# A change to a kernel

A Trainium2 kernel in raw Bass. Each change is traced through the code before it is run; then its result is given, and at the end why.

## The inputs

From the reference program:

~~~python
kernel_name = 'mk_xattn_ffn_d2_seqx_r4_72fc23'
~~~

The reference program's inputs, by name, type and shape:

~~~text
x: float32 [4, 512, 256]
ctx_1024: float32 [4, 512, 256]
L0_xattn_Wq: float32 [256, 256]
L0_xattn_bq: float32 [256]
L0_xattn_Wk: float32 [256, 256]
L0_xattn_bk: float32 [256]
L0_xattn_Wv: float32 [256, 256]
L0_xattn_bv: float32 [256]
L0_xattn_Wo: float32 [256, 256]
L0_xattn_bo: float32 [256]
L0_ffn_W_up: float32 [1024, 256]
L0_ffn_W_down: float32 [256, 1024]
L0_ffn_W_q: float32 [512, 256]
L0_ffn_keys: float32 [4, 64, 2, 64]
L0_ffn_down_embed: float32 [1024, 256]
L0_ffn_up_embed: float32 [1024, 256]
L1_xattn_Wq: float32 [256, 256]
L1_xattn_Wk: float32 [256, 256]
L1_xattn_Wv: float32 [256, 256]
L1_ffn_ln_gamma: float32 [256]
L1_ffn_ln_beta: float32 [256]
L1_ffn_gate_w: float32 [8, 256]
L1_ffn_w1: float32 [8, 512, 256]
L1_ffn_w2: float32 [8, 256, 512]
~~~

## The kernel

This version passes the check below. Parts that the changes do not touch are left out, as marked.

~~~python
from collections import Counter, namedtuple
from contextlib import ExitStack
import numpy as np
import concourse.bass as bass
from concourse import mybir
ALU = mybir.AluOpType
ACT = mybir.ActivationFunctionType
AX = mybir.AxisListType.X
F32 = mybir.dt.float32
F32R = mybir.dt.float32r
F16 = mybir.dt.float16
U32 = mybir.dt.uint32
P = 128
B, T, D = 4, 512, 256
TT, KC = T // P, D // P
H, DH = 16, 16
HG = 4
NG = H // HG
NU = NG * TT
NPAIR = H // 2
SCALE = DH ** -0.5
BIAS, UNITS = 0.1, 10
HALF = 64
BROW = 3 * DH
NB = 2 * TT
# ... lines 26 to 35 stand in the diff
NE = 1024
EC = NE // P
RH, NK, RD = 4, 64, 64
NX = NE // NK
YK = NK // 2
DELTA = 2.0 ** -22
NTL = B * TT
FRONT, YBANK = 6, 7
RING, KEEP = 3, (3, 3, 2, 3)
ME, MF = 8, 512
MC = MF // P
# ... lines 47 to 54 left out
TAB = {"expert": (0, ME), "upto": (ME, (ME - 1) * ME), "tile": (ME + (ME - 1) * ME, NTILE)}
# ... lines 56 to 59 left out
def shape_constants():
# ... lines 61 to 76 left out
    low = np.stack([(i % HALF) // DH == part for part in (1, 2)], 1).astype(np.float32)
# ... lines 78 to 80 left out
        at, n = TAB[name]
        tab[:, at:at + n] = value
    put("expert", e)
    put("upto", (e[None, :] <= e[:-1, None]).reshape(-1))
    put("tile", np.arange(NTILE))
    put("row", i[:, None])
    put("base", CAP * e)
    put("token", P * np.arange(B * TT)[None, :] + i[:, None])
    return {
        "c_tab": tab, "c_before": (i[:, None] < i[None, :]).astype(np.float16),
        "c_ident": np.eye(P, dtype=np.float32),
        "c_dist": np.abs(i[:, None] - i[None, :]).astype(np.float32),
# ... lines 93 to 99 stand in the diff
PREPARE = {**halves(-21, "k"), **halves(-17, "q"), **halves(-13, "v")}
PREPARE[-21] += (("xt", 0, None),)
PREPARE[-20] += (("xt", 1, None),)
PREPARE_SECOND = whole({-16: ("k", 0), -15: ("k", 1), -14: ("xt", 0), -13: ("xt", 1), -12: ("q", 0), -11: ("q", 1), -10: ("v", 0), -9: ("v", 1)})
FINISH = {**whole({20: ("on", 0), 21: ("on", 1)}), **halves(23, "wo")}
FINISH_2 = {**whole({20: ("on", 0), 21: ("on", 1)}), **halves(22, "wo")}
FINISH_LAST = whole({21: ("on", 0), 22: ("on", 1), 23: ("wo", 0), 24: ("wo", 1)})
ROUTE = whole({23: ("gt", 0), 24: ("gt", 1), 25: ("gl", 0), 31: ("rk", 0)})
ROUTE_LAST = whole({25: ("gt", 0), 26: ("gt", 1), 27: ("gl", 0), 31: ("rk", 0)})
# ... lines 109 to 115 stand in the diff
BUSY = {LASTU + 5: 2, LASTU + 13: 3}
STEPS = (range(-HG, LASTU + 9), range(-HG, LASTU + 18))
PREPARE_1 = whole({-18: ("k", 0), -17: ("k", 1), -14: ("xt", 0), -13: ("xt", 1), -12: ("q", 0), -11: ("q", 1), -10: ("v", 0), -9: ("v", 1)})
PREPARED = ((None, PREPARE_1, PREPARE, PREPARE), (None, PREPARE_SECOND, PREPARE, PREPARE))
STACKS = (None, 10, 12, 12)
NEXT_CTX = ((2, -9), (-HG, -9))
# ... lines 122 to 127 stand in the diff
            nonlocal n, rounded
# ... lines 129 to 144 stand in the diff
            add("first", kind, 0, i)
        for U in STEPS[L]:
            steps.setdefault(U, [])
            extra = []
            for b in range(B):
                prepare = PREPARED[L][b]
                if b and U - NU * b in prepare:
                    extra += [(kind, b, i, half) for kind, i, half in prepare[U - NU * b]]
                extra += [(kind, b, i, half) for kind, i, half in CLOSED[L][b].get(U - NU * b, ())]
            if L == 0 and U in START:
                extra.append((START[U][0], 0, START[U][1], None))
# ... lines 156 to 164 stand in the diff
            if U == -1:
                if L == 0:
                    add(U, "v", 0, 0)
                add(U, "m", 0, 0)
                if L == 0:
                    add(U, "v", 0, 1)
            if U == 2:
                add(U, "m", 0, 1)
# ... lines 173 to 179 stand in the diff
        if 0 <= s - 3 < NTL:
            order += [("at", s - 3, 0), ("at", s - 3, 1)]
        if s + 2 < NTL:
            order.append(("sim", s + 2, 0))
        if s % 2 and (s + 3) // 2 < NTL // 2:
            order.append(("xt", (s + 3) // 2, 0))
        if s in (13, 14):
            order.append(("k", 0, s - 13))
        if s == 15:
            order += [("v", 0, 0), ("v", 0, 1), ("cx", 0, 0), ("cx", 0, 1), ("q", 0, 0), ("q", 0, 1)]
        if 2 <= s + 1 < NTL:
# ... lines 191 to 208 left out
def build(nc, a, out):
    ctx = ExitStack()
    with ctx:
        sb = lambda name, shape, dt=F32: ctx.enter_context(nc.sbuf_tensor(name, shape, dt))
        sem = lambda name: ctx.enter_context(nc.semaphore(name))
# ... lines 214 to 238 left out
        negmax = sb("negmax", [P, 2, HG * TT])
        m_sb = sb("m_sb", [HG * TT, 2, P], F32R)
        rec = sb("rec", [P, TT, HG])
# ... lines 242 to 258 left out
        eb = lambda name, shape, dt=F32: early.enter_context(nc.sbuf_tensor(name, shape, dt))
        sq = eb("sq", [P, NPAIR, T], F32R)
        sk = eb("sk", [P, NPAIR, T], F32R)
# ... lines 262 to 271 left out
        with ExitStack() as first:
            wst = first.enter_context(nc.sbuf_tensor("wst", [P, 2, EW], F32R))
# ... lines 274 to 346 left out
        ff1s = [half_of(sq, i).rearrange("p (k n) -> p k n", k=KC) for i in range(2)]
        downs = [half_of(sk, i).rearrange("p (k n) -> p k n", k=KC) for i in range(2)]
        wst_hl = [wst[:, i].rearrange("p (w i n) -> p w i n", w=2, i=2) for i in range(2)]
        raw = [moe_w[:, i].rearrange("p (w n) -> p w n", w=2) for i in range(2)]
        col = lambda name: tab[:, TAB[name][0]:sum(TAB[name])]
        st_rows = pt[:, 0:2, :]
        st_dist = pt[:, 3, 0:P]
        st_wq = wst[0:RD, 1, 0:8 * D].bitcast(F32).rearrange("p (a d) -> p a d", d=D)
        st_keys = wst[0:RD, 1, 8 * D:8 * D + RH * 2 * NK].bitcast(F32)
        wret_full = wst[:, 1, 2560:2560 + KC * RH * 2 * NK].rearrange("p (k n) -> p k n", k=KC).bitcast(F32)
        bo_full = wk[1][:, 0, :]
        bv_wide = last_up[:].rearrange("p (k m) -> p k m", k=KC)
        wfirst = wst[:, 0, 0:4 * KC * P].bitcast(F32).rearrange("p (w k e n) -> p w k e n", w=2, k=KC, e=2)
        bfirst = wst[:, 0, 3072:3080].bitcast(F32).rearrange("p (w i e) -> p w i e", w=2, i=2)
        low_rows = wst[:, 0, 3080:3082].bitcast(F32)
# ... lines 362 to 368 stand in the diff
        order4 = ring_order()
        pair_of = lambda item: ps[:, 2 + 2 * (pairs[item] % 2):4 + 2 * (pairs[item] % 2), :].rearrange("p a t -> p (a t)")
        s_x = [sem(f"x_in{b}") for b in range(B)]
        s_ctx = [sem(f"ctx_in{i}") for i in range(2)]
        s_wk = sem("key_weights_in"); s_wqk = sem("query_weights_in"); s_w = sem("weights_in"); s_late = sem("late_weights_in"); s_ci = sem("consts_in")
        s_selin = sem("selector_in"); s_sel = sem("selector_ready")
        s_conv = sem("consts_ready"); s_ms = sem("memsets_done"); s_fps = sem("first_pairs_psum"); s_fpl = sem("first_pairs_high"); s_fp = sem("first_pairs_stacked"); s_fb = sem("first_pairs_bias_in"); s_wf = sem("first_weights_arranged")
        s_wrl = sem("wret_split"); s_gi = sem("gate_weights_scaled"); s_wr = sem("ret_weights_in"); s_dk = sem("first_key_rows_written"); s_rows_in = sem("row_patterns_in"); s_crow = sem("const_rows_ready"); s_crowp = sem("const_rows_ready_later"); s_one = sem("one_row_ready"); s_rowin = sem("one_rows_in")
        s_bo_bc = sem("bo_ready"); s_va0 = sem("v_pads_ready")
        s_lnv = sem("ln_var"); s_lnd = sem("ln_sd"); s_rstd = sem("ln_rstd"); s_ln = sem("ln_out"); s_ln0 = sem("ln_out_first")
        s_job = sem("job_psum"); s_jd = sem("job_emptied_dve"); s_ja = sem("job_emptied_act")
        s_hi = sem("qk_high"); s_dw = sem("rows_written"); s_ld = [sem(f"stack_in{g}") for g in range(NG)]
        s_mr = [sem(f"max_rows_in{i}") for i in range(2)]
        s_st = sem("scoresT_psum"); s_e = sem("probs_ready")
# ... lines 383 to 390 left out
        s_bh = sem("first_tiles_high"); s_v1 = sem("ln1_seed"); s_r1 = sem("ln1_rstd"); s_cn = sem("first_norm_out"); s_v2 = sem("ln2_seed"); s_r2 = sem("ln2_rstd")
# ... lines 392 to 406 left out
        x_split = lambda p: (s_jd, at[0, "nx", 0, p].done) if p < 2 else (s_xsl, p - 1)
        t_split = lambda n: (s_jd, at[0, "nt", 0, n].done) if n < 2 else (s_tl, n - 1)
        kcut = lambda w: w.rearrange("(k p) n -> p k n", p=P)
        rows_out = lambda n: 128 * n - 64
        tokens_of = lambda job: slice(0, T) if job.half is None else slice(T // 2 * job.half, T // 2 * (job.half + 1))
# ... lines 412 to 414 left out
        def _(sp):
            def load_ctx(L, b):
                if L == 0 and b >= 2:
                    sp.wait_ge(s_job, at[0, "v", b - 2, 1].n + 1)
                if L == 1 and b < 2:
                    sp.wait_ge(s_job, at[0, "v", b + 2, 1].n + 1)
                if L == 1 and b == 2:
                    sp.wait_ge(s_front, front["v", 0, 1] + 1)
                if L == 1 and b == 3:
                    sp.wait_ge(s_job, at[1, "v", 1, 1].n + 1)
                sp.dma_start(ctxT[:, b % 2], kcut(a["ctx"][b])).then_inc(s_ctx[b % 2], 16)
            def write_rows(L, b, kind, s):
# ... lines 427 to 429 left out
                else:
                    sp.wait_ge(s_jd, at[L, kind, b, s].done)
                dst = rows[L, b, j].rearrange("l p t -> p l t")
                alone, both = (0, slice(1, 3)) if kind == "k" else (2, slice(0, 2))
# ... lines 434 to 436 left out
            def load_stacks(L, b, g):
                if b:
                    sp.wait_ge(s_st, 2 * (LASTU * L + NU * (b - 1) + 4 * g + 3) + 2)
                if g == 0:
                    sp.wait_ge(s_dw, rows_out(B * L + b + 1))
                for s in range(2):
                    stack(L, b, g, s, sq)
                    stack(L, b, g, s, sk)
            def stack(L, b, g, s, dst):
                src = rows[L, b, s if dst is sq else 2 + s].rearrange("l (i e) t -> (l i) e t", e=NPAIR)
                sp.dma_start(dst[HALF * s:HALF * s + BROW, 2 * g:2 * g + 2, :].bitcast(F32), src[:, 2 * g:2 * g + 2, :]).then_inc(s_ld[g], 16)
            def load_max(L, b, g):
                n = NG * (B * L + b) + g
                sp.wait_ge(s_jd, at[L, "m", b, g].done)
                for s in range(2):
                    sp.dma_start(sq[HALF * s + MROW[L]:HALF * s + MROW[L] + 1, 2 * g:2 * g + 2, :].bitcast(F32),
                                 m_sb[8 * s:8 * s + 8, n % 2, :].bitcast(F32)).then_inc(s_mr[n % 2], 16)
            def first_rows():
# ... lines 455 to 459 left out
                for s in range(2):
                    sp.dma_start(sk[HALF * s + MROW[1]:HALF * s + MROW[1] + 1, :, :].bitcast(F32),
                                 one_row[0:1, 0, :].bitcast(F32).unsqueeze(1).broadcast_to([1, NPAIR, T])).then_inc(s_rowin, 16)
                for g in range(NG):
                    for s in range(2):
                        stack(1, 0, g, s, sk)
# ... lines 466 to 469 left out
                for g in range(NG):
                    for s in range(2):
                        stack(1, 0, g, s, sq)
            def attention(L):
                for U in STEPS[L]:
                    for b in range(B):
                        u = U - NU * b
# ... lines 477 to 479 left out
                        for kind, i, half in prepare.get(u - 1, ()) if b else ():
# ... lines 481 to 489 left out
            for s in range(2):
                sp.dma_start(st_rows[HALF * s + BROW:HALF * s + BROW + NB + 1], a["c_rows"]).then_inc(s_rows_in, 16)
# ... lines 492 to 498 left out
            for dst, src in ((st_wq, a["w_ret"].rearrange("(a n) d -> n a d", n=RD)), (st_keys, a["keys"].rearrange("n h p k -> n (h p k)"))):
# ... lines 500 to 506 left out
            for s in range(2):
                stack(0, 0, 1, s, sk)
            sp.wait_ge(s_dw, rows_out(1))
            for s in range(2):
                stack(0, 0, 1, s, sq)
            load_max(0, 0, 0)
            sp.wait_ge(s_crowp, 4)
            for g in range(2, NG):
                for s in range(2):
                    stack(0, 0, g, s, sk)
                    stack(0, 0, g, s, sq)
# ... lines 518 to 528 left out
            sp.wait_ge(s_st, 4 * LASTU)
            sp.wait_ge(s_pv, 2 * LASTU)
# ... lines 531 to 552 left out
        def _(pool):
# ... lines 554 to 576 left out
            def wret_low(k):
                pool.wait_ge(s_ja, at[0, "wr", 0, k].done)
                pool.tensor_tensor(wret[:, 1, k, :], wret_full[:, k, :], wret[:, 0, k, :].bitcast(F32), ALU.subtract).then_inc(s_wrl, 1)
            def bias_out():
                pool.wait_ge(s_ja, at[0, "gb", 0, 0].done)
                pool.tensor_tensor(bo_bc[:], bo_full, bo_bc[:], ALU.add).then_inc(s_bo_bc, 1)
            def norm(L, b, blocks=range(TT)):
# ... lines 584 to 587 left out
                else:
                    pool.wait_ge(s_job, at[L, "xt", b - 1, 1].n + 1)
# ... lines 590 to 601 left out
            for pairs_of in (slice(2, 4), slice(4, NPAIR)):
                for i, dst in enumerate((sk, sq)):
# ... lines 604 to 640 left out
            def near_bias(U):
                c = U % TT
                for half in range(2):
                    pool.wait_ge(s_e, 2 * U + half + 1)
# ... lines 645 to 658 left out
            for U in range(LASTU):
# ... lines 660 to 783 left out
            for U in STEPS[1]:
                if U >= 6 and U % 4 == 2 and U - 6 < LASTU - 4:
                    b, g = divmod((U - 6) // 4, NG)
                    cols = slice(64 * g, 64 * g + 64)
                    pool.wait_ge(s_jd, at[1, "ot", b, g].done)
# ... lines 789 to 791 left out
                if U in (7, 23):
                    norm(1, 2 + (U - 7) // NU)
                b, part = divmod(U - 21, NU)
# ... lines 795 to 797 left out
                b, part = divmod(U - 33, NU)
# ... lines 799 to 807 left out
                if U in range(41, 57, 2):
                    if U == 41:
                        pool.wait_ge(s_job, at[1, "v", B - 1, 1].n + 1)
# ... lines 811 to 820 left out
        def _(act):
# ... lines 822 to 825 left out
            def empty(L, job):
                act.wait_ge(s_job, job.n + 1)
                src = ps[:, job.bank, :]
                if job.kind == "xt":
                    act.copy(xnT[:, job.i, :], src).then_inc(s_ja, 1)
                if job.kind == "on":
                    if L == 0 and job.b == B - 1 and job.i == 0:
                        act.wait_ge(s_top, 2)
                    act.copy(xnT[:, job.i, :], src).then_inc(s_ja, 1)
                if job.kind == "nx":
                    if job.i == 0:
                        act.wait_ge(s_dw, rows_out(B))
                    act.copy(xst[job.i][:, 0].rearrange("p k t -> p (k t)"), src).then_inc(s_bh, 1)
                if job.kind == "nt":
                    act.copy(turned[job.i][:, 0], src).then_inc(s_bh, 1)
                if job.kind == "gt":
                    act.copy(xnT3[:, job.i, :], src).then_inc(s_ja, 1)
                if job.kind == "wr":
                    act.copy(wret[:, 0, job.i, :], src)
                    act.copy(wret_full[:, job.i, :], src).then_inc(s_ja, 1)
                if job.kind == "gb":
                    act.copy(bo_full, src[:, 0:D])
                    act.copy(gbc[:], src[:, D:D + 2 * ME].rearrange("p (i e) -> p i e", i=2)).then_inc(s_ja, 1)
                if job.kind == "v":
# ... lines 850 to 854 left out
                    ins.then_inc(s_ja, 1)
# ... lines 856 to 870 left out
            def attention(L):
                if L == 0:
                    first_pairs("k")
                for job in table[L]["first"]:
                    if job.kind == "k" and job.i == 0:
                        act.wait_ge(s_ci, 16 * NCI)
                        act.activation(near[:], st_dist, ACT.Exp, scale=-BIAS).then_inc(s_nr, 1)
# ... lines 878 to 880 left out
                for U in STEPS[L]:
                    Ug = LASTU * L + U
# ... lines 883 to 887 left out
                    if L == 0 and U == LASTU:
# ... lines 889 to 891 left out
                    if U >= 5 and U % 4 == 1 and U - 5 < LASTU:
                        n = (Ug - 5) // 4
                        act.wait_ge(s_pv, 4 * n + 4)
                        if U > 5:
                            act.wait_ge(s_job, at[L, "ot", (U - 9) // NU, (U - 9) % NU // 4].n + 1)
                        act.copy(oT[:], ps[:, OBANK, :]).then_inc(s_oT, 1)
                    if L == 0 and U == LASTU + 1:
# ... lines 899 to 906 left out
                    if L == 0 and U in (3, 4):
                        cols = slice(NX * YK * (U - 3), NX * YK * (U - 2))
                        act.wait_ge(s_selin, 16)
                        act.copy(sel[:, cols], st_sel[:, cols]).then_inc(s_sel, 1)
                    if L == 0 and U == 24:
                        act.copy(one_row[0:1, 0, :].rearrange("p (a t) -> p a t", t=P), ones[0:1, :].unsqueeze(1).broadcast_to([1, T // P, P])).then_inc(s_one, 1)
                    if L == 1 and U >= 30 and U % NU == 14 and U < 30 + LASTU:
                        act.wait_ge(s_gm, (U - 30) // NU + 1)
                        act.activation(ee[:], lg2[:], ACT.Exp).then_inc(s_ge, 1)
                    for half in range(2):
                        if 0 <= U < LASTU:
# ... lines 918 to 925 stand in the diff
                                    empty(L, job)
            def first_pairs(kind):
                which = int(kind == "k")
                act.wait_ge(s_fb, 16 * 2)
                if kind == "q":
                    act.wait_ge(s_conv, 3)
                for e in range(2):
                    n = 2 * (1 - which) + e
                    act.wait_ge(s_fps, n + 1)
                    act.activation(first_high[:, n, :], ps[:, 2 + n, :], ACT.Identity, bias=bfirst[:, which, 1, e:e + 1],
                                   scale=low_rows[:, which:which + 1]).then_inc(s_fpl, 1)
            def first_query_rows(s):
                act.wait_ge(s_jd, at[0, "q", 0, s].done)
# ... lines 939 to 945 left out
            for i, dst in enumerate((sk, sq)):
# ... lines 947 to 956 left out
            def sim_copy(n):
                act.wait_ge(*(s_job, at[0, "nt", 0, n - 2].n + 1) if n < 4 else (s_front, front["T", n - 2, 0] + 1))
# ... lines 959 to 964 left out
            def expand(n, h):
# ... lines 966 to 973 left out
                act.activation(weight(n, h), pair_of(("S", n, h)), ACT.Exp, bias=negm[:, n % RING, h:h + 1]).then_inc(s_pe, 1)
            def small_exp(n):
                act.activation(ex[:, n % RING], ex[:, n % RING], ACT.Exp).then_inc(s_small, 1)
# ... lines 977 to 981 left out
            def weight_silu(n, h):
# ... lines 983 to 985 left out
                act.activation(weight(n, h), weight(n, h), ACT.Silu, scale=rz[:, n % RING, h:h + 1]).then_inc(s_w4, 1)
            def clamped_silu(n):
                act.wait_ge(s_cl, n + 1)
                flat = e64[:, n % RING].rearrange("p h i j -> p (h i j)")
                act.activation(flat, flat, ACT.Silu, scale=hdc[:, n % RING:n % RING + 1], accum_out=wc[:, n:n + 1]).then_inc(s_wc, 1)
# ... lines 991 to 1064 left out
            def scale(j):
# ... lines 1066 to 1069 left out
                act.activation(yo[:, j % 3, :], ps[:, 6 + j % 2, 0:D], ACT.Copy, scale=wsel[:, j:j + 1]).then_inc(s_y, 1)
            act.wait_ge(s_tile, 1)
            tile_hi(0)
            for j in range(NTILE):
                gelu(j)
                if j + 1 < NTILE:
                    tile_hi(j + 1)
                if j >= 1:
                    scale(j - 1)
                gelu_hi(j)
            scale(NTILE - 1)
# ... lines 1081 to 1092 stand in the diff
                return ins
            def extra(L, job, part):
                b, i = job.b, job.i
                dst = ps[:, job.bank, :]
                if part == 0:
                    bank_free(job)
                if job.kind in ("xt", "on", "gt") and part == 0:
                    src = {"xt": xn, "on": on, "gt": x_tok[:, b]}[job.kind]
                    if job.kind == "on":
                        pe.wait_ge(s_jd, at[L, "ot", b, NG - 1].done)
                    for t in range(TT):
                        if job.kind == "xt" and i == 0:
                            pe.wait_ge(s_ln if b else s_ln0, TT * ((B - 1) * L + b - 1 if b else L) + t + 1)
                        if job.kind == "gt" and i == 0 and t == 0:
                            pe.wait_ge(s_res, NG * (b + 1))
                        ins = pe.transpose(dst[:, t * P:(t + 1) * P], src[:, t, i * P:(i + 1) * P], ident[:])
                    ins.then_inc(s_job, 1)
                if job.kind == "gl" and part == 0:
                    pe.wait_ge(s_ja, at[1, "gt", b, 1].done)
# ... lines 1112 to 1115 left out
                    ins.then_inc(s_job, 1)
                if job.kind == "wr" and part == 0:
# ... lines 1118 to 1123 left out
                    ins.then_inc(s_job, 1)
                if job.kind == "gb" and part == 0:
# ... lines 1126 to 1131 left out
                    ins.then_inc(s_job, 1)
                if job.kind == "nx" and part == 0:
# ... lines 1134 to 1137 left out
                    ins.then_inc(s_job, 1)
                if job.kind == "ns" and part == 0:
                    pe.wait_ge(s_wrl, KC)
                    pe.wait_ge(s_jd, at[0, "nx", 0, 0].done)
                    for k in range(KC):
                        ins = products(dst, lambda j: xst[0][:, j, k, i * P:(i + 1) * P], lambda j: wret[:, j, k, :], k == 0, k == KC - 1)
                    ins.then_inc(s_job, 1)
                if job.kind == "nt" and part == 0:
                    pe.wait_ge(s_jd, at[0, "ns", 0, i].done)
                    for h in range(RH):
                        ins = pe.transpose(dst[:, h * P:(h + 1) * P], simcat[i][:, 2 * NK * h:2 * NK * (h + 1)], ident[:])
                    ins.then_inc(s_job, 1)
                if job.kind == "rk" and part == 0:
# ... lines 1151 to 1155 left out
                    ins.then_inc(s_job, 1)
                if job.kind in "kq":
# ... lines 1158 to 1160 left out
                    if part == 0 and job.kind == "q":
                        pe.wait_ge(s_ja, at[L, "xt", b, 1].done)
                    tok = tokens_of(job)
                    ins = pe.matmul(dst[:, tok], w[L][:, part, i * P:(i + 1) * P], src[:, part, tok], start=(part == 0), stop=(part == 1))
                    if part:
                        ins.then_inc(s_job, 1)
                if job.kind in ("v", "wo"):
                    w, src = (wv[L], ctxT[:, b % 2]) if job.kind == "v" else (wo, xnT)
                    if job.kind == "wo" and part == 0:
                        pe.wait_ge(s_ja, at[L, "on", b, 1].done)
                    t = 2 * i + part
                    if job.half in (None, part):
                        for k in range(KC):
                            ins = pe.matmul(dst[:, part * D:(part + 1) * D], src[:, k, t * P:(t + 1) * P], w[:, k, :], start=(k == 0), stop=(k == KC - 1))
                        if part or job.half is not None:
# ... lines 1176 to 1202 stand in the diff
                g, c = divmod(u, TT)
                Ug = LASTU * L + U
                if L == 0:
                    pe.wait_ge(s_near, 2 * U + 1)
                else:
                    pe.wait_ge(s_e, 2 * Ug + 2)
                if u == 0 and (b or L == 0):
                    pe.wait_ge(s_ja, at[L, "v", b, 1].done)
                if c == 0 and Ug:
                    pe.wait_ge(s_oT, Ug // 4)
                for j in range(HG):
                    if L == 0 and j == 2:
                        pe.wait_ge(s_near, 2 * U + 2)
                    ins = pe.matmul(ps[32 * j:32 * j + 32, OBANK, :], v_aug[:, b % 2, c, HG * g + j, :],
                                    pt[:, 4 * (U % 2) + j, :], start=(c == 0), stop=(c == TT - 1))
                ins.then_inc(s_pv, 1)
            def turn_out(L, job):
                bank_free(job)
                pe.wait_ge(s_oT, NG * (B * L + job.b) + job.i + 1)
                for t in range(TT):
                    ins = pe.transpose(ps[:, job.bank, t * P:(t + 1) * P], oT[:, t * P:(t + 1) * P], ident[:])
                ins.then_inc(s_job, 1)
            def keep_busy(count):
                for i in range(count):
# ... lines 1227 to 1233 stand in the diff
                which, src = (1, ctxT[:, 0]) if kind == "k" else (0, xnT)
                for e in range(2):
                    for k in range(KC):
                        ins = pe.matmul(ps[:, 2 + 2 * (kind == "q") + e, :], wfirst[:, which, k, e, :], src[:, k, :], start=(k == 0), stop=(k == KC - 1))
                    ins.then_inc(s_fps, 1)
            def attention(L):
                if L == 0:
                    pe.wait_ge(s_ms, 3)
                    keep_busy(6)
                    pe.wait_ge(s_wk, 16 * 2)
# ... lines 1244 to 1250 left out
                    first_pairs("k")
                    pe.wait_ge(s_ci, 16 * NCI)
                for job in table[L]["first"]:
                    if job.kind == "k" and job.i == 1:
                        pe.wait_ge(s_conv, 2)
                        pe.wait_ge(s_wqk, 16 * 3)
                        pe.wait_ge(s_ja, at[0, "xt", 0, 1].done)
                        first_pairs("q")
                    for part in range(2):
                        extra(L, job, part)
# ... lines 1261 to 1304 stand in the diff
                    for job in around[0:1]:
                        for part in range(2):
                            extra(L, job, part)
                    if 1 <= U <= LASTU:
                        values(L, U - 1)
                    for job in jobs:
                        if job.kind == "ot":
                            turn_out(L, job)
                        if job.kind == "m":
                            turn_max(L, job)
                    if L and U == -1:
                        finish_tile(NTL - 1)
                    for job in around[1:2]:
                        for part in range(2):
                            extra(L, job, part)
# ... lines 1320 to 1343 left out
            def similarity(n):
                front_free(("sim", n, 0))
                pe.wait_ge(*x_split(n // 2))
                tok = slice((n % 2) * P, (n % 2 + 1) * P)
# ... lines 1348 to 1356 left out
            def hidden(n):
# ... lines 1358 to 1361 left out
                tok = slice((n % 2) * P, (n % 2 + 1) * P)
# ... lines 1363 to 1445 left out
            for s in range(NTL):
# ... lines 1447 to 1461 left out
                if s == 0:
                    pe.wait_ge(s_jd, at[0, "wo", B - 1, 1].done)
# ... lines 1464 to 1528 left out
            for j in range(NTILE):
# ... lines 1530 to 1533 left out
                if j:
                    down(j - 1, before)
                turn_gelu(j)
                before, w0 = w0, w1
            down(NTILE - 1, before)
        @block.vector
        def _(dve):
# ... lines 1541 to 1562 left out
            def inverse_root(dst, var):
                own_wait(root_seed(dst, var, root[:, 0, 0:dst.shape[-1]]))
                for i in range(NEWTON):
                    if i:
                        own_wait(ins)
                    ins = root_round(dst)
                return ins
            def empty(L, job):
                dve.wait_ge(s_job, job.n + 1)
                src = ps[:, job.bank, :]
                b, i = job.b, job.i
# ... lines 1574 to 1581 stand in the diff
                    tok = tokens_of(job)
                    dve.wait_ge(s_hi, job.turn)
                    dve.scalar_tensor_tensor(out=hl[:, j, 1, tok], in0=src[:, tok], scalar=0.0 if L else bqk[:, which, i:i + 1], in1=hl[:, j, 0, tok].bitcast(F32),
                                             op0=ALU.max if L else ALU.add, op1=ALU.subtract).then_inc(s_jd, 1)
                if job.kind == "nx":
                    dve.wait_ge(s_bh, i + 1)
                    dve.tensor_tensor(xst[i][:, 1].rearrange("p k t -> p (k t)"), src,
                                      xst[i][:, 0].rearrange("p k t -> p (k t)").bitcast(F32), ALU.subtract).then_inc(s_jd, 1)
                if job.kind == "ns":
                    dve.tensor_copy(simcat[i], src).then_inc(s_jd, 1)
                if job.kind == "nt":
                    dve.wait_ge(s_bh, 2 + i + 1)
                    dve.tensor_tensor(turned[i][:, 1], src, turned[i][:, 0].bitcast(F32), ALU.subtract).then_inc(s_jd, 1)
                if job.kind == "m":
                    n = NG * (B * L + b) + i
                    if n >= 2:
                        dve.wait_ge(s_mr[n % 2], 32 * (n // 2))
                    dve.tensor_copy(m_sb[:, n % 2, :], src[0:HG * TT, 0:P]).then_inc(s_jd, 1)
                if job.kind == "ot":
                    o4 = src.rearrange("p (t j c) -> p t j c", t=TT, j=HG)
                    if b or i:
                        dve.wait_ge(s_jd, at[L, "ot", (NG * b + i - 1) // NG, (i - 1) % NG].done)
                    own(dve.reciprocal(rec[:], o4[:, :, :, DH]))
                    own.wait()
                    if L == 1 and b:
                        dve.wait_ge(s_res, NG * (b - 1) + i + 1)
                    dve.tensor_tensor(on[:, :, 64 * i:64 * (i + 1)].rearrange("p t (j c) -> p t j c", c=DH), o4[:, :, :, 0:DH],
                                      rec[:].unsqueeze(3).broadcast_to([P, TT, HG, DH]), ALU.mult).then_inc(s_jd, 1)
                    if (L, b, i) == (1, B - 1, NG - 1):
                        cols = slice(64 * i, 64 * i + 64)
                        dve.wait_ge(s_jd, job.done)
# ... lines 1613 to 1617 left out
                if job.kind == "wo":
# ... lines 1619 to 1621 left out
                    dve.tensor_tensor(dst, src[:, tokens_of(job)], dst, ALU.add).then_inc(s_jd, 1)
            def attention(L):
# ... lines 1624 to 1627 left out
                for job in table[L]["first"]:
                    if job.kind == "k" and job.i == 1:
                        first_pairs("q")
                    if job.by == "d":
                        empty(L, job)
                for U in STEPS[L]:
                    for job in table[L][U]:
                        if job.by == "d":
# ... lines 1636 to 1646 left out
                    b, part = divmod(U - 27, NU)
                    if L == 0 and 0 <= b < 3 and part in (0, 1):
                        if part == 0:
                            dve.wait_ge(s_jd, at[0, "wo", b, 1].done)
# ... lines 1651 to 1661 left out
                    if L == 0 and U == LASTU:
                        root_seed(rstd1[:, TT:3 * TT], mv1[:, TT:3 * TT, 1], root[:, 0, 0:2 * TT]).then_inc(s_v1, 1)
                    if L == 0 and U == LASTU + 1:
                        dve.wait_ge(s_wh, 1)
                        dve.tensor_tensor(downs[1], wdown_e[:], downs[0].bitcast(F32), ALU.subtract).then_inc(s_wl, 1)
                    if L == 0 and U == LASTU + 4:
# ... lines 1668 to 1676 left out
                    b, part = divmod(U - 19, NU)
                    if L == 1 and 0 <= b < B:
                        if part in (0, 1):
                            dve.wait_ge(s_res, NG * (b + 1))
# ... lines 1681 to 1695 left out
            def first_pairs(kind):
# ... lines 1697 to 1701 left out
                for e in range(2):
                    n = 2 * (1 - which) + e
                    dve.wait_ge(s_fpl, n + 1)
                    for s in range(2):
                        r = slice(HALF * s, HALF * s + BROW)
                        dve.scalar_tensor_tensor(out=(sk if which else sq)[r, e, :], in0=ps[r, 2 + n, :], scalar=bfirst[r, which, 0, e:e + 1],
                                                 in1=first_high[r, n, :].bitcast(F32), op0=ALU.add, op1=ALU.subtract).then_inc(s_fp, 1)
            def norm1_first(p):
                dve.wait_ge(s_job, at[0, "xt", B - 1, 1].n + 1)
                dve.wait_ge(s_jd, at[0, "wo", 0, 1].done)
                for t in range(2 * p, 2 * p + 2):
                    dve.tensor_scalar(xnb_first[p][:, t % 2, :], x_tok[:, 0, t, :], mv1[:, t, 0:1], rstd1[:, t:t + 1], ALU.subtract, ALU.mult).then_inc(s_n1, 1)
            def top8(n):
# ... lines 1715 to 1717 left out
                dve.wait_ge(*(s_jd, at[0, "ns", 0, n].done) if n < 2 else (s_fe, front["sim", n, 0] + 1))
# ... lines 1719 to 1725 left out
                own(dve.tensor_reduce(mag[:], sxy[:, r].rearrange("p h s j -> p h (s j)"), AX, ALU.add, apply_absolute_value=True))
# ... lines 1727 to 1773 left out
            def gate_logits(job, src):
# ... lines 1775 to 1778 left out
                dve.tensor_tensor(lg[:], src[:, :, 0:ME], lg2[:], ALU.subtract).then_inc(s_jd, 1)
                dve.wait_ge(s_jd, job.done)
# ... lines 1781 to 1793 left out
            def gate_pick(b):
                own.wait()
                for i in range(2):
                    own(dve.tensor_tensor(pick[:, i], per_e(col("expert")), per_t(two_e[:, i, :]), ALU.is_equal))
# ... lines 1798 to 1800 left out
                own(dve.tensor_copy(pay[:, b % 2, :, D + ME], col("token")[:, TT * b:TT * (b + 1)]))
                own.wait()
                dve.tensor_tensor(pick16[:], pick[:, 0], pick[:, 1], ALU.add).then_inc(s_pick, 1)
            def gate_weights(b):
                dve.wait_ge(s_ge, b + 1)
                own_wait(dve.tensor_reduce(gz[:], ee[:], AX, ALU.add))
# ... lines 1807 to 1810 left out
            def place_tokens(job, src):
                b = job.b
                src = src[:, 0:(TT + 1) * ME].rearrange("p (t e) -> p t e", e=ME)
                count = col("base") if b == 0 else base[:]
                own_wait(dve.tensor_tensor(place[:], src[:, 0:TT], count.unsqueeze(1).broadcast_to([P, TT, ME]), ALU.add))
                dve.tensor_tensor(base[:], src[:, TT], count, ALU.add).then_inc(s_jd, 1)
            def place_rows(b):
                own_wait(dve.tensor_tensor(pick_row[:], pick[:], place[:].unsqueeze(1).broadcast_to([P, 2, TT, ME]), ALU.mult))
                own_wait(dve.tensor_reduce(rowf[:], pick_row[:], AX, ALU.add))
                own_wait(dve.tensor_copy(rowi[:, b], rowf[:]))
                dve.sem_inc(s_rows, 1)
            def tile_tables():
                per_tile = lambda v, n: v.unsqueeze(1).broadcast_to([P, NTILE, n])
                per_e = lambda v, n: v.unsqueeze(2).broadcast_to([P, NTILE, n])
                dve.wait_ge(s_jd, at[1, "rk", B - 1, 0].done)
                own_wait(dve.tensor_tensor(cnt[:], base[:], col("base"), ALU.subtract))
# ... lines 1827 to 1830 left out
                own_wait(dve.tensor_tensor(upto[:], col("upto").rearrange("p (c e) -> p c e", e=ME), tiles[:].unsqueeze(1).broadcast_to([P, ME - 1, ME]), ALU.mult))
                own_wait(dve.tensor_reduce(cum[:], upto[:], AX, ALU.add))
                own_wait(dve.tensor_tensor(past[:], per_e(col("tile"), ME - 1), per_tile(cum[:], ME - 1), ALU.is_ge))
                own_wait(dve.tensor_reduce(tile_e[:], past[:], AX, ALU.add))
                own_wait(dve.tensor_tensor(past[:], past[:], per_tile(tiles[:, 0:ME - 1], ME - 1), ALU.mult))
                own_wait(dve.tensor_reduce(tile_s[:], past[:], AX, ALU.add))
                own(dve.tensor_tensor(is_e[:], per_tile(col("expert"), ME), per_e(tile_e[:], ME), ALU.is_equal))
                own_wait(dve.tensor_tensor(tile_s[:], col("tile"), tile_s[:], ALU.subtract))
# ... lines 1839 to 1844 left out
                own_wait(dve.tensor_reduce(tile_n[:], past8, AX, ALU.add))
                own_wait(dve.scalar_tensor_tensor(out=skip[:], in0=tile_s[:], scalar=col("row"), in1=tile_n[:], op0=ALU.add, op1=ALU.is_ge))
# ... lines 1847 to 1858 left out
            dve.tensor_scalar(wq[0][:], wq[0][:], SCALE * UNITS, None, ALU.mult).then_inc(s_conv, 1)
            dve.wait_ge(s_conv, 1)
            first_weights(0)
            dve.tensor_scalar(bqk[:, 0, :], bqk[:, 0, :], SCALE * UNITS, None, ALU.mult).then_inc(s_conv, 1)
            dve.wait_ge(s_fb, 16 * 2)
            dve.tensor_scalar(bfirst[:, 0], bfirst[:, 0], SCALE * UNITS, None, ALU.mult).then_inc(s_conv, 1)
# ... lines 1865 to 1889 left out
            def norms8(n):
                r = n % RING
                dve.wait_ge(s_small, n + 1)
                own(dve.tensor_reduce(zz[:], ex[:, r, 2 * RH:3 * RH, :], AX, ALU.add))
# ... lines 1894 to 1928 left out
            dve.wait_ge(s_jd, at[0, "wo", B - 1, 1].done)
# ... lines 1930 to 1985 left out
            def tile_dest(j):
# ... lines 1987 to 1993 left out
                own_wait(dve.tensor_reduce(wsel[:, j:j + 1], mix[:], AX, ALU.add))
# ... lines 1995 to 2006 left out
def layout(i):
# ... lines 2008 to 2013 left out
    for which, (name, low) in enumerate((("q", 1), ("k", 2))):
        for e in range(2):
            for s in range(2):
                head = f(f"L0_xattn_b{name}")[(2 * e + s) * DH:(2 * e + s + 1) * DH]
                for part in range(3):
                    at_row = HALF * s + DH * part
# ... lines 2020 to 2022 left out
    return {
# ... lines 2024 to 2027 left out
        "w_ret": c(f("L0_ffn_W_q")), "keys": c(f("L0_ffn_keys").transpose(3, 0, 2, 1)),
# ... lines 2029 to 2044 left out
~~~

## The check

Each version is built for the chip and then run in the instruction-level simulator with its race detector on. The run must end, and the outputs must be finite and agree with the reference within bounds. A version can fail by a data race, a semaphore race, a deadlock, NaN or inf, wrong values, a read of memory that it has not written, or a refusal by the build. The simulator fills memory that was never written with NaN and refuses most reads of bytes that still belong to an earlier tile. The race detector takes semaphore waits and drains, with what follows from them, as order. Queue order serves between TensorE's matmuls and transposes, except in the row-tile case below; on another engine it does not order a compute instruction's write after an earlier compute instruction's read, whatever the distance. It also counts as data races, when nothing orders them, two engines on one PSUM bank and 32-partition quadrant, reads included; two matmuls from different row tiles of one tiling mode into one bank and quadrant; and two Pool instructions in which different Q7 cores both read or both write the same 16 partitions, the cores being counted from each operand's start partition. A wait on an engine's compute instruction covers its earlier compute instructions. Most reads of SBUF or PSUM bytes last written under another tensor's name are refused, padding included.

## Change 1, to the kernel above

~~~diff
--- before.py
+++ after.py
@@ -26,10 +26,10 @@
 MROW = (BROW + NB, BROW)
 LEAD = 7
 LASTU = B * NU
-JBANK = (0, 1, 7)
-AHEAD = (0, 1, 7, 2, 3, 4)
-EARLY = (0, 1, 3, 2, 4, 5)
+JBANK = 7
+NPAIRS = 3
 LAST = (7, 6)
+FIRST_BANKS = (0, 1, 7)
 OBANK = 6
 FF = 1024
 FC = FF // P
@@ -93,7 +93,7 @@
         "c_rows": rows, "c_low": low,
         "c_sel": sel.reshape(2 * NK, -1),
     }
-Job = namedtuple("Job", "n kind b i by done bank after half turn")
+Job = namedtuple("Job", "n kind b i by done bank after half turn banks")
 EMPTIED_BY_ACT = ("xt", "v", "on", "gt", "wr", "gb")
 halves = lambda at, kind: {at + 2 * i + h: ((kind, i, h),) for i in range(2) for h in range(2)}
 whole = lambda steps: {at: (job + (None,),) for at, job in steps.items()}
@@ -109,7 +109,7 @@
 CLOSED = ((FINISH, FINISH, FINISH_2, FINISH_LAST), (ROUTE, ROUTE, ROUTE, ROUTE_LAST))
 FIRST = (("xt", 0), ("xt", 1), ("k", 0), ("k", 1), ("q", 0))
 START = {-3: ("q", 1), 8: ("wr", 0), 9: ("wr", 1), 13: ("gb", 0)}
-MORE = {0: 6, 1: 6, 2: 6, 3: 5, 4: 5, 5: 5, 6: 5, 7: 5, 8: 5}
+MORE = {0: 6, 1: 6, 2: 6, 3: 6, 5: 6, 7: 6}
 AHEAD_B = {57: ("nx", 0), 58: ("ns", 0), 59: ("ns", 1), 60: ("nt", 0), 61: ("nt", 1), 62: ("nx", 1)}
 SPLIT_OUT = (8, 15, 20, 27, 32, 39, 44, 51)
 LOAD_RAW = (15, 16, 22, 28, 34, 40)
@@ -122,6 +122,13 @@
 def attention_jobs():
     n, count, table, at, turn, last = 0, {"a": 0, "d": 0}, [], {}, Counter(), {}
     rounded = 0
+    keys = {}
+    def occupy(banks):
+        return tuple({id(last[bank]): last[bank] for bank in banks if bank in last}.values())
+    def next_pair():
+        turn["pair"] += 1
+        first = 2 * ((turn["pair"] - 1) % NPAIRS)
+        return (first, first + 1)
     for L in range(2):
         steps = {}
         def add(U, kind, b, i, half=None):
@@ -129,16 +136,31 @@
             rounded += kind in "kq"
             by = "a" if kind in EMPTIED_BY_ACT else "d"
             count[by] += 1
-            if L == 0 and U != "first" and U > LASTU:
-                banks = LAST
+            if U == "first":
+                banks = (FIRST_BANKS[turn[U] % len(FIRST_BANKS)],)
+                turn[U] += 1
+            elif L == 0 and U > LASTU:
+                banks = (LAST[turn["last"] % len(LAST)],)
+                turn["last"] += 1
+            elif kind == "s":
+                banks = next_pair()
+            elif kind == "ot" or (kind, i, U) == ("v", 1, -1) or L and U < 0 or any(job.banks == (JBANK,) for job in steps[U] if job.kind != kind != "m"):
+                banks = next_pair()[0:1]
             else:
-                banks = AHEAD if L == 0 and U != "first" and U < 0 else EARLY if L and U < 0 else JBANK
-            bank = banks[turn[banks] % len(banks)]
-            turn[banks] += 1
-            job = Job(n, kind, b, i, by, count[by], bank, last.get(bank), half, rounded)
-            at[L, kind, b, i] = last[bank] = job
+                banks = (JBANK,)
+            job = Job(n, kind, b, i, by, count[by], banks[0], occupy(banks), half, rounded, banks)
+            at[L, kind, b, i] = job
+            for bank in banks:
+                last[bank] = job
             steps.setdefault(U, []).append(job)
             n += 1
+        def add_keys(U, half):
+            banks = next_pair()
+            done = 2 * (LASTU * L + U) + half + 1
+            job = Job(-1, "key", U, half, "e", done, banks[0], occupy(banks), None, 0, banks)
+            keys[L, U, half] = job
+            for bank in banks:
+                last[bank] = job
         steps["first"] = []
         scored = 0
         for kind, i in FIRST if L == 0 else ():
@@ -156,9 +178,15 @@
             if L == 0 and U in AHEAD_B:
                 extra.append((AHEAD_B[U][0], 0, AHEAD_B[U][1], None))
             more = MORE.get(U, 4)
-            scores = [("s", n // (4 * NU), n % (4 * NU), None) for n in range(scored, min(scored + more, 4 * LASTU))]
+            scores = [("s", n // (4 * NU), n % (4 * NU), None) for n in range(scored, min(scored + more, 4 * LASTU), 2)]
             scored += more
-            for kind, b, i, half in scores[:2] + extra + scores[2:]:
+            if 0 <= U < LASTU:
+                add_keys(U, 0)
+            for kind, b, i, half in scores[:1] + extra:
+                add(U, kind, b, i, half)
+            if 0 <= U < LASTU:
+                add_keys(U, 1)
+            for kind, b, i, half in scores[1:]:
                 add(U, kind, b, i, half)
             if U >= 6 and U % 4 == 2 and U - 6 < LASTU:
                 add(U, "ot", (U - 6) // NU, (U - 6) % NU // 4)
@@ -173,7 +201,7 @@
             if U % 4 == 1 and 1 < U < LASTU - 3:
                 add(U, "m", (U + 3) // NU, (U + 3) % NU // 4)
         table.append(steps)
-    return table, at, n, count
+    return table, at, n, count, keys
 def front_order():
     order = []
     for s in range(NTL + 3):
@@ -362,7 +390,7 @@
         first_high = wst[:, 0, 1024:1024 + 4 * T].rearrange("p (n t) -> p n t", n=4)
         st_sel = wst[:, 0, 0:2 * NX * YK].bitcast(F32)
         ps = ctx.enter_context(nc.psum_tensor("ps", [P, 8, 512], F32))
-        table, at, jobs, emptied = attention_jobs()
+        table, at, jobs, emptied, keys = attention_jobs()
         front = {item: n for n, item in enumerate(front_order())}
         order6 = front_order()
         pairs = {item: n for n, item in enumerate(ring_order())}
@@ -918,8 +946,9 @@
                             if half == 0 and U >= 2:
                                 act.wait_ge(s_pv, Ug - 1)
                             act.wait_ge(s_st, 2 * Ug + half + 1)
+                            bank = keys[L, U, half].bank
                             act.activation(pt[:, 4 * (U % 2) + 2 * half:4 * (U % 2) + 2 * half + 2, :],
-                                           ps[:, 2 + 2 * half:4 + 2 * half, :], ACT.Exp, scale=(BIAS, SCALE)[L]).then_inc(s_e, 1)
+                                           ps[:, bank:bank + 2, :], ACT.Exp, scale=(BIAS, SCALE)[L]).then_inc(s_e, 1)
                         if half == 0:
                             for job in table[L][U]:
                                 if job.kind in ("xt", "k", "q", "v", "on", "gt", "wr", "gb", "nx", "nt"):
@@ -1081,12 +1110,12 @@
         @block.tensor
         def _(pe):
             def emptied_by(job):
-                pe.wait_ge({"a": s_ja, "d": s_jd}[job.by], job.done)
+                pe.wait_ge({"a": s_ja, "d": s_jd, "e": s_e}[job.by], job.done)
             def bank_free(job):
-                if job.after:
-                    emptied_by(job.after)
-            def last_ahead(L, bank):
-                return max(job for U in STEPS[L] if U < 0 for job in table[L][U] if job.bank == bank)
+                for before in job.after:
+                    emptied_by(before)
+            def last_in(L, bank, U):
+                return max((job for u in range(-HG, U) for job in table[L][u] if bank in job.banks))
             def products(dst, lhs, rhs, first, last):
                 for i, j in ((0, 0), (0, 1), (1, 0)):
                     ins = pe.matmul(dst, lhs(i), rhs(j), start=(first and i == j == 0), stop=(last and i == 1))
@@ -1176,27 +1205,29 @@
                             ins.then_inc(s_job, 1)
             def score(L, job):
                 v, i = divmod(job.i, 4)
-                pair, t, s = v // 2, 2 * (v % 2) + i // 2, i % 2
+                pair, t = v // 2, 2 * (v % 2) + i // 2
                 if v % 4 == 0 and i == 0:
                     if L == 0 and job.b == 0 and v == 0:
                         pe.wait_ge(s_fp, 8)
                     else:
                         pe.wait_ge(s_ld[v // 4], 64 * (B * L + job.b + (v > 0)))
                 bank_free(job)
-                r = slice(HALF * s, HALF * s + MROW[L])
-                pe.matmul(ps[:, job.bank, :], sq[r, pair, t * P:(t + 1) * P], sk[r, pair, :], start=True, stop=True).then_inc(s_job, 1)
+                for s in range(2):
+                    r = slice(HALF * s, HALF * s + MROW[L])
+                    ins = pe.matmul(ps[:, job.bank + s, :], sq[r, pair, t * P:(t + 1) * P], sk[r, pair, :], start=True, stop=True)
+                ins.then_inc(s_job, 1)
             def scores_by_key(L, U, half):
                 b, u = divmod(U, NU)
                 g, c = divmod(u, TT)
                 n = NG * (B * L + b) + g
                 if c == 0 and half == 0:
                     pe.wait_ge(s_mr[n % 2], 32 * (n // 2 + 1))
-                if U:
-                    pe.wait_ge(s_e, 2 * (LASTU * L + U - 1) + half + 1)
+                key = keys[L, U, half]
+                bank_free(key)
                 pair = 2 * g + half
                 for s in range(2):
                     r = slice(HALF * s, HALF * s + MROW[L] + 1)
-                    ins = pe.matmul(ps[:, 2 + 2 * half + s, :], sk[r, pair, c * P:(c + 1) * P], sq[r, pair, :], start=True, stop=True)
+                    ins = pe.matmul(ps[:, key.bank + s, :], sk[r, pair, c * P:(c + 1) * P], sq[r, pair, :], start=True, stop=True)
                 ins.then_inc(s_st, 1)
             def values(L, U):
                 b, u = divmod(U, NU)
@@ -1227,7 +1258,7 @@
                     pe.matmul(ps[:, 5, :].rearrange("p (a t) -> p a t", t=P), ones[:], ones[:].unsqueeze(1).broadcast_to([P, 512 // P, P]), start=True, stop=True)
             def turn_max(L, job):
                 bank_free(job)
-                pe.wait_ge(s_jd, at[L, "s", job.b, 16 * job.i + 15].done)
+                pe.wait_ge(s_jd, at[L, "s", job.b, 16 * job.i + 14].done)
                 n = NG * (B * L + job.b) + job.i
                 pe.transpose(ps[0:HG * TT, job.bank, 0:P], negmax[:, n % 2, :], ident[:]).then_inc(s_job, 1)
             def first_pairs(kind):
@@ -1261,44 +1292,38 @@
                 if L:
                     pe.wait_ge(s_rowin, 16 * 2)
                 for U in STEPS[L]:
-                    if L and U == 0:
-                        for bank in EARLY[2:]:
-                            emptied_by(last_ahead(1, bank))
                     if L and U in BUSY:
                         keep_busy(BUSY[U])
                     if L == 0 and U == LASTU + 1:
                         pe.wait_ge(s_e, 2 * LASTU)
+                        for bank in range(2, 6):
+                            emptied_by(last_in(0, bank, LASTU + 1))
                         pe.wait_ge(s_sel, 2)
                         logits(0, 0)
                         logits(0, 1)
                     if L == 0 and U == LASTU + 4:
                         for bank in (0, 1):
-                            emptied_by(max(job for job in at.values() if job.n < at[0, "ot", B - 1, NG - 1].n and job.bank == bank))
+                            emptied_by(last_in(0, bank, LASTU + 1))
                         hidden(0)
                         logits(0, 2)
                         logits(0, 3)
-                    if L == 0 and U == 0:
-                        for bank in AHEAD[3:]:
-                            emptied_by(last_ahead(0, bank))
                     jobs = table[L][U]
                     around = [job for job in jobs if L == 0 and U == -1 and job.kind == "v"]
                     scores = [job for job in jobs if job.kind == "s"]
                     extras = [job for job in jobs if job not in around and job.kind in ("xt", "k", "q", "v", "on", "wo", "gt", "gl", "rk", "wr", "gb", "nx", "ns", "nt")]
-                    keys = 0 <= U < LASTU
-                    if keys:
+                    by_key = 0 <= U < LASTU
+                    if by_key:
                         scores_by_key(L, U, 0)
                     if L and U == 0:
                         pe.wait_ge(s_x2, NTL // 2)
                     for job in scores[0:1]:
                         score(L, job)
-                    for job in scores[1:2]:
-                        score(L, job)
                     for job in extras:
                         extra(L, job, 0)
                         extra(L, job, 1)
-                    if keys:
+                    if by_key:
                         scores_by_key(L, U, 1)
-                    for job in scores[2:]:
+                    for job in scores[1:]:
                         score(L, job)
                     if L and U < 0:
                         finish_part(NTL - 2, U + HG)
@@ -1574,8 +1599,8 @@
                 if job.kind == "s":
                     v, r = divmod(i, 4)
                     n = NG * (B * L + b) + v // 4
-                    col = 8 * (r % 2) + 4 * (v // 2 % 2) + 2 * (v % 2) + r // 2
-                    dve.tensor_reduce(negmax[:, n % 2, col:col + 1], src, AX, ALU.max, negate=True).then_inc(s_jd, 1)
+                    col = 4 * (v // 2 % 2) + 2 * (v % 2) + r // 2
+                    dve.tensor_reduce(negmax[:, n % 2, col:col + 9:8], ps[:, job.bank:job.bank + 2, :], AX, ALU.max, negate=True).then_inc(s_jd, 1)
                 if job.kind in ("k", "q"):
                     which = int(job.kind == "k")
                     j = 2 * which + i
~~~

### Trace

1. Hunks in order.
- Constants: JBANK becomes 7; NPAIRS=3 and FIRST_BANKS are added; AHEAD and EARLY go.
- Job gains `banks`, and `after` becomes a tuple.
- MORE becomes 6 at U=0,1,2,3,5,7, else 4.
- attention_jobs: new `occupy`, `next_pair`, `add_keys`; bank rules; scores step by 2 with the key passes placed among them.
- The return and its unpacking gain `keys`.
- ACT exp reads `ps[:, bank:bank+2]`.
- PE helpers: `emptied_by` knows s_e; `bank_free` loops; `last_in` replaces `last_ahead`.
- `score` does two matmuls and one s_job increment; `scores_by_key` takes its pair from `keys`; turn_max waits on index 16i+14.
- PE attention: waits at U==0 removed, those at LASTU+1 and LASTU+4 rewritten, score order changed.
- DVE: one reduce over two banks into negmax columns col and col+8.

2. Does PE order match n order? DVE and ACT wait `s_job, job.n + 1`. Table order is key0, scores[:1], extra, key1, scores[1:], ot, then v/m. PE order is `scores_by_key(L, U, 0)`, `scores[0:1]`, extras, `scores_by_key(L, U, 1)`, `scores[1:]`, around[0:1], values, ot/m, around[1:2]. At U=-1 the table adds v0, m, v1 and PE runs v0, m, v1. Keys carry n=-1 and do not advance n. The orders agree, so the `last` chain is the true issue order too.

3. First trips, L=0. FIRST gives xt0→0, xt1→1, k0→7, k1→0, q0→1. At U=-4 score 0 takes (0,1), after = k1, q0; score 2 takes (2,3). Banks 2..5 hold the first_pairs output, which `last` does not know. The first score does `pe.wait_ge(s_fp, 8)`; the eight increments are DVE's reads, each following s_fpl from ACT. Both readers are therefore covered before banks 2..5 are rewritten. q1 at U=-3 goes to bank 7 behind k0. v0 is in bank 7, m in 7 behind v0, v1 in a fresh pair.

4. Score counts. Before U=0: 16. U=0..2: 34. U=3: 40, U=4: 44, U=5: 50, U=6: 54, U=7: 60, U=8: 64, U=9: 68, then 4 a step, reaching 256 at U=56. turn_max needs 16 at U=-1, 32 at U=2, 48 at U=5, 64 at U=9, 80 at U=13 (84 by then). All are met. Indices are even, so `at[L,"s",b,16*i+14]` exists and is the last job of the group. Group starts 16, 32, 48, 64 fall at U=0, 2, 5, 9, as the old counts gave, so the s_ld waits do not move ahead of SP's loads.

5. negmax reuse: index 32 (slot 0 again) is issued at U=2, after m(0,0) at U=-1; DVE's wait on that score's s_job covers the earlier transpose. Index 48 comes at U=5 after m(0,1) at U=2; index 64 at U=9 after m at U=5. No overwrite races a read.

6. Columns. Old: `8*(r%2)+4*(v//2%2)+2*(v%2)+r//2`. New: r is 0 or 2, col at most 7, slice col:col+9:8 gives col and col+8, at most 15 of 16. Input [P,2,512] reduced over X gives [P,2], bank+s mapping to column 8s. In `score`, t = 2*(v%2)+i//2 keeps the same query tile. The values are the same, and one PSUM tensor input is legal for VectorE.

7. The two score matmuls use row tiles at 0 and 64; can they share a bank? s=0 goes to the even bank, s=1 to the odd, always. The increment is on the second; MATMULs complete in program order by the Trainium skill's TensorE page. One wait covers both.

8. Steady step, pairs p: key0 p, s0 p+1, key1 p+2, s1 p (waits exp of key0), next key0 p+1 (waits DVE s0), next s0 p+2 (waits exp of key1). Could ACT be stuck? It does exp half 0, empties the ACT jobs of U, then exp half 1. Those jobs are extras, which PE issues before key1. The ACT jobs issued after key1 (v at U=-1) lie in a step without keys. exp at U waits `s_pv, Ug - 1`, meaning values(U-2), issued in PE step U-1. With an extra on a pair: key1 waits exp of key0 only. With U=0 and three scores, s2 waits s0. With ot at U=6: ot waits s0 and s_oT 1, from the copy at ACT step 5, which needs values(3) from PE step 4. No cycle appears.

9. s_e counts: `done = 2*(LASTU*L+U)+half+1` matches exps in order half 0, half 1. Is every predecessor of both banks waited? `occupy` collects over both. A one-bank job (ot in the even bank) leaves the odd bank's last user in `last`; a later pair user waits for both. This holds.

10. Removed waits. The U==0 waits on last_ahead protected keys in banks 2..5; key bank_free now does that. At LASTU+1, logits take banks 2..5: `s_e, 2*LASTU` plus last_in over u up to 64. max compares n, unique in the table. At LASTU+4 banks 0,1 get the same treatment, s_e already waited. Jobs at U>64 still alternate 7, 6: ot(66)→7, on(69)→6, after turn_out waited s_oT 16.

11. L=1 entry. U<0 jobs use pairs in 0..5 only, never 7, where the first layer's tail may still accumulate. Bank 7 is first taken after `pe.wait_ge(s_x2, NTL // 2)` at U==0; key0 before it sits in a pair. Banks 0..5 carry ring and hidden data read by ACT or others, and the starting pair phase now differs from the old 0,1,3,2,4,5. The old order already touched 0,1,2,3 at U=-4 and 4,5 at U=-3. The first score waits s_ld[0] for stacks of L=1, whose q rows need ACT and DVE work at s=15; the waits for the last ring reads are in lines left out. This is the place the printed code does not close completely.

12. keep_busy writes bank 5 at U=69 and 77 of L=1. Single jobs of L=1 take only even banks or 7. The last keys (U=60..63, eight consecutive pairs at least) revisit every pair and values(63) waits the final s_e, so bank 5 has no reader. The expert stage needs rows from place_rows after rk, emptied by DVE, later than every ot; its own bank waits are left out.

13. Names: the PE local `keys` became `by_key`, so `keys[L, U, half]` reaches the outer dict. `steps[U]` exists before `any(...)` reads it. A left-out use of an odd score index would fail, but none is printed.

14. Weighing: no certain fault found. The riskiest new access is the L=1 score writing a pair at U=-4 after the front stage; the s_ld wait is its printed guard. Next is key1 over a pair shared with scores, closed by `for before in job.after: emptied_by(before)`. The forecast is a pass, with a data race on PSUM as the likeliest alternative.

Verdict before the run: it passes the check (chance of passing: 80 in 100).

### Result

The version deadlocked.

~~~text
DeadlockException: Deadlock detected!
simulate(): machine quiescent with 26 timeline(s) still parked — deadlock:
  core 0 I-14715: parked on SemWait { wait: SyncWait { sync_type: semaphore, id: 182, ant_name: Some("first_tiles_high"), wait_mode: sem_ge_imm, wait_value: Some(3), wait_reg: None }, receive_overhead_ns: 7 }
  core 0 I-1526: parked on SemWait { wait: SyncWait { sync_type: semaphore, id: 148, ant_name: Some("probs_ready"), wait_mode: sem_ge_imm, wait_value: Some(124), wait_reg: None }, receive_overhead_ns: 35 }
[cut]
~~~

## Trying a fix

The message, which is cut, shows a wait for `first_tiles_high` >= 3. Its printed form is DVE's `dve.wait_ge(s_bh, 2 + i + 1)` for ("nt", 0). By `AHEAD_B`, ACT raises `s_bh` in the order nx0, nt0, nt1, nx1, so 3 is the copy of nt1. Change 1 sends nt0 (U=60) and nt1 (U=61) both to bank 7 by `banks = (JBANK,)`. PE's `bank_free` for nt1 then waits for DVE to empty nt0, DVE waits for ACT's nt1 copy, and ACT waits for PE. Key pass 1 of step 61 follows, so `probs_ready` never reaches 2*61+2 = 124, likely Pool's `near_bias` wait. nt1 waits for 4, nx1's copy, and would close the same cycle. The waits must name each job's own increment: 1, 2, 3, 4. Correcting them keeps the single bank; nx1 must then wait for 4, not 2.

~~~diff
--- before.py
+++ after.py
@@ -1610,5 +1610,5 @@
                                              op0=ALU.max if L else ALU.add, op1=ALU.subtract).then_inc(s_jd, 1)
                 if job.kind == "nx":
-                    dve.wait_ge(s_bh, i + 1)
+                    dve.wait_ge(s_bh, 3 * i + 1)
                     dve.tensor_tensor(xst[i][:, 1].rearrange("p k t -> p (k t)"), src,
                                       xst[i][:, 0].rearrange("p k t -> p (k t)").bitcast(F32), ALU.subtract).then_inc(s_jd, 1)
@@ -1616,5 +1616,5 @@
                     dve.tensor_copy(simcat[i], src).then_inc(s_jd, 1)
                 if job.kind == "nt":
-                    dve.wait_ge(s_bh, 2 + i + 1)
+                    dve.wait_ge(s_bh, i + 2)
                     dve.tensor_tensor(turned[i][:, 1], src, turned[i][:, 0].bitcast(F32), ALU.subtract).then_inc(s_jd, 1)
                 if job.kind == "m":
~~~

Each DVE subtraction now waits for ACT's copy of its own job, so nt0 empties bank 7 before nt1 and nt1 before nx1, and both cycles are gone. The waits still cover the high half that each subtraction reads, and keep the two engines apart in the bank. The new counts rest on ACT's table order. The run stopped near step 61, so the ring stage and the second layer's entry over changed pairs remain untried and may hide a race. Chance of passing: 77 in 100.

The patched version passed the check.

The run confirms that waits for 1, 2, 3 and 4 end the deadlock and that no second fault appears in the check; the patched version was not run on a chip. The patch cures the fault and gives up no part of the change. The `nx` hunk was not tested alone. That Pool's `near_bias` held the other wait is an inference: its wait on `s_e` is printed and gives 124 for U=61 and half 1, but its call is left out and the message names no engine. The places that the forecast left open passed.

## Why change 1 failed

A wait that must end before a bank is free must not need an increment from a job queued behind that same bank. The rule comes from the code: `bank_free` waits for every job in `after`. Before the change the banks rotated over (0, 1, 7), so nt1 did not wait for nt0 and the excessive wait was harmless. nx1's wait for 2 was covered by nt1's earlier wait for 4. A chip would hang on these waits too (not run).

The trace in hindsight. Step 8 went wrong. It asked "Could ACT be stuck?", ran a steady step, U=-1, U=0 and U=6, and closed with "No cycle appears." It never ran U=60 to 62, where consecutive jobs share bank 7, and never looked at what DVE awaits before freeing that bank.

Step 9 checked that each predecessor is awaited, but not whether it can finish without its successor. No step visited `dve.wait_ge(s_bh, 2 + i + 1)`, printed in full. Counting the increments in `AHEAD_B` order would have shown that it asks for one more than the tile's own copy gives.

The score counts in steps 4 and 5 hold. Step 14 named a data race as the likeliest alternative; the first run showed none before the deadlock, and the patched version passed with the race detector on.

To carry over. When a change makes consecutive jobs share one PSUM bank, list for each job the semaphore values its emptying engine awaits, in increment order, and check that none comes from a later job that now waits for that same bank.
